# The last batch's layers 2 and 3 rebuilt as a dedicated tail: transposed adjacency held in the score ring, four PSUM accumulators, direct hand-over of the last attention blocks

A Trainium2 kernel in raw Bass, reviewed for correctness before it was run.

## The reference

~~~python
import numpy as np
import jax
import jax.numpy as jnp
def _softmax(x, axis=-1):
    return jax.nn.softmax(x, axis=axis)
def _gelu(x):
    return jax.nn.gelu(x, approximate=True)
def _silu(x):
    return jax.nn.silu(x)
def _sigmoid(x):
    return jax.nn.sigmoid(x)
def _layernorm(x, axis=-1, eps=1e-5):
    m = jnp.mean(x, axis=axis, keepdims=True)
    v = jnp.var(x, axis=axis, keepdims=True)
    return (x - m) / jnp.sqrt(v + eps)
def _scatter_add(tgt, idx, src, axis=0):
    return tgt.at[idx].add(src)
def _segment_sum(src, seg, n):
    return jax.ops.segment_sum(src, seg, n)
kernel_name = 'mk_adj_resnorm_d4_adj_128_1881da'
def setup_inputs(seed: int = 0):
    np.random.seed(seed)
    _w = jnp.asarray
    def _rec_inputs():
        import jax
        import jax.numpy as jnp
        _gk = jax.random.key(seed)
        x = -0.0005207 + 1.001 * jax.random.normal(jax.random.fold_in(_gk, 1), (8, 2048, 128), jnp.float32)
        _w = (1.0 + jnp.arange(2048, dtype=jnp.float32)) ** -0.5
        _w = _w / _w.mean()
        _pij = jnp.clip(0.015625 * _w[:, None] * _w[None, :], 0.0, 1.0)
        _a = jax.random.uniform(jax.random.fold_in(_gk, 2), (8, 2048, 2048)) < _pij
        _a = jnp.logical_or(_a, jnp.swapaxes(_a, -1, -2))
        _a = jnp.logical_or(_a, jnp.eye(2048, dtype=bool))
        _af = _a.astype(jnp.float32)
        _af = _af * jax.random.uniform(jax.random.fold_in(_gk, 3), (8, 2048, 2048), jnp.float32, 0.05, 1)
        adj = _af
        return x, adj
    x, adj = _rec_inputs()
    def _L0_gnn_setup():
        import jax, jax.numpy as jnp
        import numpy as np
        key = jax.random.key(seed)
        k1, k2, k3 = jax.random.split(key, 3)
        B, N, F_in, F_out = (8, 2048, 128, 128)
        x = jax.random.normal(k1, (B, N, F_in), dtype=jnp.float32)
        adj = jax.random.uniform(k2, (B, N, N), dtype=jnp.float32)
        W = jax.random.normal(k3, (F_out, F_in), dtype=jnp.float32) * (1.0 / np.sqrt(F_in))
        b = jnp.zeros((F_out,), dtype=jnp.float32)
        return {'x': x, 'adj': adj, 'W': W, 'b': b}
    _L0_gnn_all = _L0_gnn_setup()
    _L0_gnn_in = {k: v for k, v in _L0_gnn_all.items() if k in ('W', 'b', )}
    del _L0_gnn_all
    def _L1_gnn_setup():
        import jax, jax.numpy as jnp
        import numpy as np
        B, T, IN_CH, OUT_CH = (4, 512, 128, 128)
        NEG_INF = -1e+22
        key = jax.random.key(seed)
        kx, ka, kq, kk, kp = jax.random.split(key, 5)
        x = jax.random.normal(kx, (B, T, IN_CH), dtype=jnp.float32)
        adj = jax.random.normal(ka, (B, T, T), dtype=jnp.float32)
        s_qk = float(np.sqrt(6.0 / (IN_CH + OUT_CH)))
        WQ = jax.random.uniform(kq, (IN_CH, OUT_CH), jnp.float32, -s_qk, s_qk)
        WK = jax.random.uniform(kk, (IN_CH, OUT_CH), jnp.float32, -s_qk, s_qk)
        s_p = float(np.sqrt(6.0 / (OUT_CH + 1)))
        p = jax.random.uniform(kp, (OUT_CH,), jnp.float32, -s_p, s_p)
        return {'x': x, 'adj': adj, 'WQ': WQ, 'WK': WK, 'p': p}
    _L1_gnn_all = _L1_gnn_setup()
    _L1_gnn_in = {k: v for k, v in _L1_gnn_all.items() if k in ('WQ', 'WK', 'p', )}
    del _L1_gnn_all
    def _L2_gnn_setup():
        import jax, jax.numpy as jnp
        import numpy as np
        B, N, F_IN, F_OUT = (8, 4096, 128, 128)
        key = jax.random.key(seed)
        k1, k2, k3, k4 = jax.random.split(key, 4)
        stdv = 1.0 / np.sqrt(F_OUT)
        inputs = jax.random.normal(k1, (B, N, F_IN), dtype=jnp.float32)
        adj = jax.random.uniform(k2, (B, N, N), dtype=jnp.float32)
        weight = jax.random.uniform(k3, (F_IN, F_OUT), minval=-stdv, maxval=stdv, dtype=jnp.float32)
        bias = jax.random.uniform(k4, (F_OUT,), minval=-stdv, maxval=stdv, dtype=jnp.float32)
        return {'input': inputs, 'adj': adj, 'weight': weight, 'bias': bias}
    _L2_gnn_all = _L2_gnn_setup()
    _L2_gnn_in = {k: v for k, v in _L2_gnn_all.items() if k in ('weight', 'bias', )}
    del _L2_gnn_all
    def _L3_gnn_setup():
        import jax, jax.numpy as jnp
        import numpy as np
        B, N, DIN, DOUT = (8, 2048, 128, 128)
        key = jax.random.key(seed)
        k1, k2, k3, k4 = jax.random.split(key, 4)
        x = jax.random.normal(k1, (B, N, DIN), dtype=jnp.float32)
        adj = jax.random.uniform(k2, (B, N, N), dtype=jnp.float32)
        W = jax.random.normal(k3, (DIN, DOUT), dtype=jnp.float32) / np.sqrt(DIN)
        b = jax.random.normal(k4, (DOUT,), dtype=jnp.float32) * 0.01
        return {'x': x, 'adj': adj, 'W': W, 'b': b}
    _L3_gnn_all = _L3_gnn_setup()
    _L3_gnn_in = {k: v for k, v in _L3_gnn_all.items() if k in ('W', 'b', )}
    del _L3_gnn_all
    return {
        "x": x,
        "adj": adj,
        "L0_gnn_W": _L0_gnn_in["W"],
        "L0_gnn_b": _L0_gnn_in["b"],
        "L1_gnn_WQ": _L1_gnn_in["WQ"],
        "L1_gnn_WK": _L1_gnn_in["WK"],
        "L1_gnn_p": _L1_gnn_in["p"],
        "L2_gnn_weight": _L2_gnn_in["weight"],
        "L2_gnn_bias": _L2_gnn_in["bias"],
        "L3_gnn_W": _L3_gnn_in["W"],
        "L3_gnn_b": _L3_gnn_in["b"],
    }
def reference(x, adj, L0_gnn_W, L0_gnn_b, L1_gnn_WQ, L1_gnn_WK, L1_gnn_p, L2_gnn_weight, L2_gnn_bias, L3_gnn_W, L3_gnn_b):
    import jax
    import jax.numpy as jnp
    def _L0_gnn_ref(x, adj, W, b):
        import jax, jax.numpy as jnp
        import numpy as np
        N = adj.shape[-1]
        adj = adj + jnp.eye(N, dtype=adj.dtype)
        d_inv_sqrt = jnp.sum(adj, axis=-1) ** (-0.5)
        adj_norm = d_inv_sqrt[:, :, None] * adj * d_inv_sqrt[:, None, :]
        out = jnp.einsum('bnm,bmf->bnf', adj_norm, x)
        out = jnp.einsum('bnf,of->bno', out, W) + b
        return out
    def _L1_gnn_ref(x, adj, WQ, WK, p):
        import jax, jax.numpy as jnp
        import numpy as np
        B, T, IN_CH, OUT_CH = (4, 512, 128, 128)
        NEG_INF = -1e+22
        mask = jnp.where(adj > 0, jnp.float32(0.0), jnp.float32(NEG_INF))
        q = x @ WQ
        k = x @ WK
        h = jax.nn.relu(q[:, None, :, :] + k[:, :, None, :])
        score = jnp.einsum('bijd,d->bij', h, p)
        att = jax.nn.softmax(score + mask, axis=-1)
        return jnp.matmul(att, x)
    def _L2_gnn_ref(input, adj, weight, bias):
        import jax, jax.numpy as jnp
        import numpy as np
        B, N, F_IN, F_OUT = (8, 4096, 128, 128)
        support = jnp.einsum('bnf,fo->bno', input, weight)
        n = adj.shape[-1]
        adj_post = adj + jnp.eye(n, dtype=adj.dtype)
        deg_inv_sqrt = jnp.sum(jnp.abs(adj_post), axis=-1) ** (-0.5)
        norm_adj = adj_post * deg_inv_sqrt[:, :, None] * deg_inv_sqrt[:, None, :]
        out = jnp.einsum('bnm,bmo->bno', norm_adj, support)
        return out + bias
    def _L3_gnn_ref(x, adj, W, b):
        import jax, jax.numpy as jnp
        import numpy as np
        B, N, DIN, DOUT = (8, 2048, 128, 128)
        degree = jnp.sum(adj, axis=2)
        d_norm = 1.0 / jnp.sqrt(degree + 1e-08)
        adj_norm = d_norm[:, :, None] * adj * d_norm[:, None, :]
        support = jnp.einsum('bnm,bmd->bnd', adj_norm, x)
        return support @ W + b
    x = _layernorm(x + _L0_gnn_ref(x, adj, L0_gnn_W, L0_gnn_b), axis=-1)
    x = _layernorm(x + _L1_gnn_ref(x, adj, L1_gnn_WQ, L1_gnn_WK, L1_gnn_p), axis=-1)
    x = _layernorm(x + _L2_gnn_ref(x, adj, L2_gnn_weight, L2_gnn_bias), axis=-1)
    x = _layernorm(x + _L3_gnn_ref(x, adj, L3_gnn_W, L3_gnn_b), axis=-1)
    return x
_drawn_inputs = setup_inputs
def setup_inputs(seed=0):
    import zlib
    import numpy as np
    out = dict(_drawn_inputs(seed))
    spreads = {'L0_gnn_b': (0.0, 0.1)}
    factors = {'L3_gnn_b': 6.047}
    for name, (base, spread) in spreads.items():
        noise = np.random.default_rng([zlib.crc32(name.encode()), seed]).standard_normal(out[name].shape)
        drawn = base * np.exp(spread * noise) if base else spread * noise
        out[name] = jnp.asarray(drawn.astype(out[name].dtype))
    for name, factor in factors.items():
        out[name] = (out[name] * factor).astype(out[name].dtype)
    return out
~~~

## The kernel before

This version passed the check below.

Parts that the change does not touch are left out, as marked.

~~~python
import concourse.bass as bass
from concourse import mybir
from contextlib import ExitStack
import numpy as np
F32 = mybir.dt.float32
F16 = mybir.dt.float16
BF16 = mybir.dt.bfloat16
I32 = mybir.dt.int32
ALU = mybir.AluOpType
ACT = mybir.ActivationFunctionType
AX = mybir.AxisListType
P = 128
BANK = 512
QUAD = 32
EPS = 1e-5
NEG_INF = -1e22
FLOAT_EXPONENT = 0x7F800000
HIGH_11_BITS = -(1 << 13)
UP = 8192.0
NORM_BOUND = 1.01 * P
def halves(words):
    return words.bitcast(F16).rearrange("p (n e) -> p n e", e=2)
def build(nc, x, adj, w0, b0, wq, wk, p, w2, b2, w3, b3, out):
    B, N, D = x.shape
    T = N // P
    CHUNKS = N // BANK
    PER = BANK // P
    STEPS = T // PER
    GROUPS = QUAD
    assert D == P and T % 2 == 0 and B > 2
    N_ACT = 12
    KIND = ["D"] * GROUPS
    for a in range(N_ACT):
        KIND[(a * GROUPS + GROUPS - 2) // N_ACT] = "A"
    N_OF = {k: KIND.count(k) for k in "AD"}
    RANK = [KIND[:g].count(KIND[g]) for g in range(GROUPS)]
    assert N_OF["A"] == N_ACT
    RING = 2
    assert N_OF["A"] % RING == 0 and N_OF["D"] % RING == 0
    HALF = N // 2
    HALF_TILES = T // 2
    UNITS = 2 * T
    PIECES = 4
    RAWS = 4
    AHEAD = 1
    PLACES = T * GROUPS
    SLOTS = [0, 6, 10, 14, 18, 23, 28]
    EVICT = {0: 4, 6: 9, 10: 13, 14: 17, 18: 22, 23: 27, 28: 31}
    SUM_UNIT = {0: 3, 6: 8, 10: 12, 14: 16, 18: 21, 23: 25, 28: 33}
    BLOCK, STEP_SHIFT = {"layer2": 2, "layer3": 6, "layer0": 10}, 8
    PIECES_AT = {-4: [0, 1], 0: [2], 2: [3], 6: [4], 10: [5], 15: [6, 7, 8], 20: [9, 10, 11], 24: [12, 13, 14], 25: [15]}
    SELF_AT, TURNED_AT, PROJECT_AT, SUM_AT, ROOT_AT, NORM_OUT_AT, STORE_AT = 15, 28, 28, 31, 33, 37, 38
    SCALE_AT = {"layer2": [-17, -14, -11, -8], "layer3": [-5, -3, -1, 11], "layer0": [-5, -3, -1, 16]}
    BIAS_AT, FIRST_LOAD_AT = 25, -8
    QK = {"turn": 47, "copy": 50, "q": 52, "q_out": 55, "k": 56, "q_store": 57, "q_split": 59, "k_out": 60,
          "q_high": 62, "k_store": 62, "q_pair_store": 63, "k_split": 68, "k_high": 70, "k_pair_store": 71}
    X1_AT, X2_AT, X0_AT = 35, 40, 45
    DIAG_AT, DEGREE_AT, DIS_AT, KEEP_AT = 9 * GROUPS - 16, 9 * GROUPS + 8, 9 * GROUPS + 9, 11 * GROUPS + 9
    adj_turned = nc.dram_tensor("adj_turned", (B * STEPS * T, P, BANK), F32, kind="Internal").ap()
    x2_kept = nc.dram_tensor("x2_kept", (B * T, P, D), F32, kind="Internal").ap()
    q_kept = nc.dram_tensor("q_kept", (B, P, N), F32, kind="Internal").ap()
    q_pair_kept = nc.dram_tensor("q_pair_kept", (B, P, N), F32, kind="Internal").ap()
    k_kept = nc.dram_tensor("k_kept", (B * T, P, P), F32, kind="Internal").ap()
    k_pair_kept = nc.dram_tensor("k_pair_kept", (B * T, P, P), F32, kind="Internal").ap()
    with ExitStack() as ctx:
        def sb(name, shape, dt=F32):
            return ctx.enter_context(nc.sbuf_tensor(name, shape, dt))
        def sem(name):
            return ctx.enter_context(nc.semaphore(name))
        big = sb("big", [P, 8 * RING, N])
# ... lines 71 to 79 left out
        att_turned = sb("att_turned", [P, 2, BANK])
        y_turned = sb("y_turned", [P, BANK])
        unread = y_turned[:].bitcast(BF16)
        ident = sb("ident", [P, P])
        w_sb = {n: sb("w_" + n, [P, P]) for n in ("layer0", "q", "k", "layer2", "layer3")}
        bias = {n: sb("bias_" + n, [P, P]) for n in ("layer0", "layer2", "layer3")}
        def q_of(b):
            return q_bufs[b % 2][:]
        def pairs_of(b):
            return pair_bufs[b % 2][:]
        def scaled(c):
            return q_bufs[c % 2][:].rearrange("p (t f) -> p t f", f=D)
        def raw(c):
            return pair_bufs[c % 2][:, 0:HALF]
        def stage(c):
            return pair_bufs[c % 2][:, HALF:N]
        def x1_turned(c):
            return raw(c)[:, 0:BANK]
        def q_new(c):
            return raw(c)[:, BANK:2 * BANK]
        k_new = x1_turned
        def high(c):
            return stage(c)[:, 0:BANK]
        def pair_new(c):
            return stage(c)[:, BANK:2 * BANK]
# ... lines 105 to 140 left out
        score = ctx.enter_context(nc.psum_tensor("score", [P, CHUNKS, BANK], F32))
        turn = [ctx.enter_context(nc.psum_tensor(f"turn{i}", [P, BANK], F32)) for i in range(2)]
        acc = [ctx.enter_context(nc.psum_tensor(f"acc{i}", [P, BANK], F32)) for i in range(2)]
# ... lines 144 to 162 left out
        first_turned_stored = sem("first_turned_stored")
        turn_full = [sem(f"turn{k}_full") for k in range(2)]
        turn_free = [sem(f"turn{k}_free") for k in range(2)]
        diag_loaded = sem("diag_loaded")
        degree_step = sem("degree_step")
        degrees_ready = sem("degrees_ready")
        roots_ready = sem("roots_ready")
        gx_loaded = [sem(f"gx{s}_loaded") for s in range(STEPS)]
        gs_ready = sem("gs_ready")
        biased = sem("biased")
        piece_loaded = [sem(f"piece{k}_loaded") for k in range(PIECES)]
        piece_used = sem("piece_used")
        layer_turned = sem("layer_turned")
        layer_projected = sem("layer_projected")
        layer_summed = sem("layer_summed")
        stats_ready = sem("stats_ready")
        moments_ready = sem("moments_ready")
        variance_ready = sem("variance_ready")
        rstd_ready = sem("rstd_ready")
        layer_output = sem("layer_output")
        out_stored = sem("out_stored")
        high_ready = sem("high_ready")
        low_written = sem("low_written")
        high_written = sem("high_written")
        q_stored = sem("q_stored")
# ... lines 188 to 216 left out
        TURN_AT = {6: 0, 10: 1, 14: 2, 18: 3}
        COPY_IN = {10: 0, 13: 1, 18: 2, 23: 3}
        MULTIPLY_AT = {10: 0, 14: 1, 18: 2, 23: 3}
        MASK_AT, EXP_AT, OUTPUT_AT = 24, 5, 6
        MASK_LOAD_AT, K_LOAD_AT = 19, 21
        def masked_at(t):
            return (1, 2)
        POOL_ROWS = [(1, 2), (1, 3)]
# ... lines 225 to 230 left out
        SUM_ROW = ((SUM_AT + STEP_SHIFT - 1) % GROUPS, 3)
# ... lines 232 to 237 left out
        LENT_ROWS = [(18, 3), (7, 3)]
# ... lines 239 to 245 left out
        OPENING, FIRST, LAST, CLOSING = -2, -1, B - 2, B - 1
# ... lines 247 to 294 left out
        MIDDLE = 0
        USES = {c: turn_uses(c) for c in (OPENING, FIRST, MIDDLE, LAST, CLOSING)}
# ... lines 297 to 323 left out
            return b * STEPS + s
        def roots_before(c):
            return c * 5 + 8
        def scored(n):
            return n * N_OF[KIND[-1]] + RING
        def flat(tiles):
            return tiles.rearrange("p t f -> p (t f)")
        def first_raw(u):
            return (q_bufs, pair_bufs)[u % RAWS // 2][1][:, u % 2 * HALF:(u % 2 + 1) * HALF]
        def first_turned(u, k):
            m = u % 2 * HALF_TILES + k * PER
            return big[:, m:m + PER, u // 2 * P:(u // 2 + 1) * P]
        def turned_four(k):
            return turn[k][:].rearrange("p (j n) -> p j n", n=P)
        @block.sync
        def _(sp):
            sp.dma_start(w_raw, w0).then_inc(w0_loaded, 16)
            for n, v in (("q", wq), ("k", wk), ("layer2", w2), ("layer3", w3)):
                sp.dma_start(w_sb[n][:], v).then_inc(weights_loaded, 16)
            sp.dma_start(p_col[:], p.rearrange("(d a) -> d a", a=1)).then_inc(weights_loaded, 16)
            for n, v in (("layer0", b0), ("layer2", b2), ("layer3", b3)):
                sp.dma_start(bias[n][:], v.rearrange("(a d) -> a d", a=1).broadcast_to([P, D])) \
                    .then_inc(weights_loaded, 16)
            rows = adj.rearrange("b (t p) m -> (b t) p m", p=P)
            nodes = x.rearrange("b (t p) f -> b p t f", p=P)
# ... lines 349 to 359 left out
            def load_raw(c, u):
                b = c + 2
                if u == 0:
# ... lines 363 to 365 left out
                    if not one_of(c, FIRST):
                        sp.wait_ge(rows_ready["D"], (c + 1) * (T * N_OF["D"]))
                        sp.wait_ge(pool_row_ready, pool_rows(c, 0))
                        sp.wait_ge(pool_sum_row_ready, sum_rows(c, 0))
# ... lines 370 to 441 left out
            def side(c, place):
# ... lines 443 to 463 left out
                for name, s in steps_at(c, place, STORE_AT):
                    if name == "layer3":
                        sp.wait_ge(layer_output, step_of(c, "layer3", s) + 1)
                        sp.dma_start(out[c, s * BANK:(s + 1) * BANK, :].rearrange("(t p) f -> p t f", p=P),
                                     gx[:, s * PER:(s + 1) * PER, :]).then_inc(out_stored, 16)
                if "layer2" in side_layers(c):
                    if place == X1_AT and not one_of(c, CLOSING):
# ... lines 471 to 485 left out
                    sp.wait_ge(turn_full[0], u - RAWS + 1)
                    sp.wait_ge(turn_full[1], u - RAWS + 1)
                    sp.wait_ge(raw_summed, u - RAWS + 1)
                    sp.wait_ge(raw_abs_summed, u - RAWS + 1)
                sp.dma_start(first_raw(u), half_rows(0, u)).then_inc(first_raw_loaded[u % RAWS], 16)
            def load_q(c):
                sp.wait_ge(q_stored, qk_step(c + 1, STEPS) * 16)
                sp.wait_ge(piece_used, piece_of(c - 1, "layer0", STEPS - 1, T, AHEAD))
                sp.dma_start(q_of(c + 1), q_kept[c + 1]).then_inc(q_loaded, 16)
                sp.wait_ge(k_stored, qk_step(c + 1, STEPS) * 16)
                sp.wait_ge(pair_stored, split_of(c + 1, STEPS, 0) * 16)
                sp.dma_start(pairs_of(c + 1), q_pair_kept[c + 1]).then_inc(q_pair_loaded, 16)
            def attention(c):
                for place in range(PLACES):
                    t, g = divmod(place, GROUPS)
                    before = not one_of(c, FIRST) or t > 0
                    side(c, place)
                    if g == MASK_LOAD_AT:
                        if before:
                            sp.wait_ge(turn_full[0], weight_use(c * T + (T + t - 1), CHUNKS - 1) + 1)
                        sp.dma_start(att[:], rows[block_of(c, t)]).then_inc(mask_loaded, 16)
                    if g == K_LOAD_AT:
                        if t + 1 < T:
                            load_k(c, t + 1)
                        elif not one_of(c, LAST):
                            load_k(c + 1, 0)
                            load_q(c + 1)
                    if block_of(c, t) > 1 and g == OUTPUT_AT + 1:
                        store_x2(block_of(c, t) - 2, t % 2)
            sp.dma_start(diag[:], diagonals[0], allow_slow_non_contiguous=True).then_inc(diag_loaded, 16)
            for u in range(RAWS):
                first_raw_load(u)
# ... lines 518 to 524 left out
            for m in range(T):
                sp.dma_start(turned_rows[:, m:STEPS * T:T, :], big[:, m, :].rearrange("p (s n) -> p s n", n=BANK)) \
                    .then_inc(first_turned_stored, 16)
            for place in range(PLACES):
                side(OPENING, place)
            keep_x1(FIRST)
            load_k(FIRST, 0)
            load_q(FIRST)
            attention(FIRST)
            for c in range(B - 2):
                attention(c)
            attention(LAST)
            for m in (B * T - 2, B * T - 1):
                store_x2(m, m % 2)
            for place in range(PLACES):
                side(CLOSING, place)
            sp.wait_ge(out_stored, B * STEPS * 16 + AHEAD)
        @block.gpsimd
        def _(pool):
            pool.memset(ident[:], 0.0).then_inc(ident_cleared, 1)
            pool.wait_ge(ident_cleared, 1)
            pool.affine_select(out=ident[:], in_=ident[:], compare_op=ALU.not_equal, fill=1.0, base=0,
                               pattern=[[-1, P]], channel_multiplier=1).then_inc(ident_ready, 1)
            pool.wait_ge(minus_half_ready, 1)
            pool.wait_ge(bound_ready, 2)
            pool.tensor_tensor(bound, bound2, plus_half, ALU.pow).then_inc(bound_ready, 1)
            def layer_root(c, name, s):
                n = step_of(c, name, s) + 1
                pool.wait_ge(moments_ready, n)
                pool.tensor_scalar(var_eps[:], moments[:, :, 1], EPS, None, ALU.add).then_inc(variance_ready, 1)
                pool.wait_ge(variance_ready, n)
                pool.tensor_tensor(rstd[:], var_eps[:], minus_half[:, 0:PER], ALU.pow).then_inc(rstd_ready, 1)
            def att_root(m):
                pool.wait_ge(att_moments_ready, m + 1)
                pool.tensor_scalar(att_var[:], att_mom[:, 1:2], EPS, None, ALU.add).then_inc(att_variance_ready, 1)
                pool.wait_ge(att_variance_ready, m + 1)
                pool.tensor_tensor(att_rstd[:], att_var[:], minus_half[:, 0:1], ALU.pow).then_inc(att_rstd_ready, 1)
            def row(c, t, g, u):
                n = block_of(c, t)
                pool.wait_ge(rows_ready["D"], n * N_OF["D"] + RANK[g] + 1)
                pool.wait_ge(q_pair_loaded, (c + 2) * 16)
                pool.wait_ge(k_loaded[t % 2], (c + 1) * (T // 2 * 32) + (t // 2 * 32 + 32))
                pool.wait_ge(rows_used["D"], n * N_OF["D"] + (RANK[g] + 1))
                pool.tensor_scalar(ring["D"][:, RANK[g] % RING * 4 + u, :], pairs_of(c + 1), 3.0e38,
                                   k_pair_cols[:, t % 2, QUAD * u + g:QUAD * u + g + 1], ALU.min, ALU.max) \
                    .then_inc(pool_row_ready, 1)
            def sum_row(c, t):
                g, u = SUM_ROW
                n = block_of(c, t)
                for name, s in sums_at(c, t):
                    pool.wait_ge(sum_begun, step_of(c, name, s) + 1)
                pool.wait_ge(q_pair_loaded, (c + 2) * 16)
                pool.wait_ge(k_loaded[t % 2], (c + 1) * (T // 2 * 32) + (t // 2 * 32 + 32))
                pool.wait_ge(rows_used["D"], n * N_OF["D"] + (RANK[g] + 1))
                pool.tensor_scalar(ring["D"][:, RANK[g] % RING * 4 + u, :], pairs_of(c + 1), 3.0e38,
                                   k_pair_cols[:, t % 2, QUAD * u + g:QUAD * u + g + 1], ALU.min, ALU.max) \
# ... lines 581 to 590 left out
            def keep_roots(c):
                pool.wait_ge(roots_ready, roots_before(c) + (1 if one_of(c, LAST) else 4))
                pool.tensor_copy(dis_use[:], dis_hold[:]).then_inc(roots_ready, 1)
            def side(c, place):
                for name, s in steps_at(c, place, ROOT_AT):
                    layer_root(c, name, s)
# ... lines 597 to 610 left out
                            att_root(block_of(c, t) - 2)
                    if g == SUM_ROW[0] and has_sum_row(c, t):
                        sum_row(c, t)
                    side(c, place)
            for place in range(PLACES):
                side(OPENING, place)
            attention(FIRST)
            for c in range(B - 2):
                attention(c)
            attention(LAST)
            for m in (B * T - 2, B * T - 1):
                att_root(m)
            for place in range(PLACES):
                side(CLOSING, place)
        @block.scalar
        def _(act):
            act.wait_ge(weights_loaded, 16 * 8)
            act.wait_ge(windows_cleared, 2)
            nc.scalar.activation(p_abs[:], p_col[:], ACT.Abs).then_inc(p_split, 1)
            nc.scalar.activation(p_sign[:], p_col[:], ACT.Sign).then_inc(p_split, 1)
            act.wait_ge(w0_turned, 1)
            nc.scalar.activation(w_sb["layer0"][:], score[:, 0, 0:P], ACT.Copy).then_inc(w0_ready, 1)
            act.wait_ge(w0_ready, 1)
            def first_unit(u):
                act.wait_ge(first_raw_loaded[u % RAWS], u // RAWS * 16 + 16)
                if u > 0:
# ... lines 637 to 639 left out
                act.wait_ge(turn_full[1], u + 1)
                nc.scalar.activation(first_turned(u, 1), turned_four(1), ACT.Copy).then_inc(turn_free[1], 1)
            def copy_unit(c, u, k):
                if k == 0:
# ... lines 644 to 647 left out
                act.wait_ge(turn_full[1], turn_use(c, ("unit", u, k)) + 1)
                nc.scalar.activation(stage(c)[:, k * BANK:(k + 1) * BANK], turn[1][:], ACT.Copy).then_inc(turn_free[1], 1)
            def sum_unit(c, u):
                act.wait_ge(raw_loaded, unit_of(c + 1, u) * 16 + 16)
# ... lines 652 to 654 left out
                if turned_steps is not None:
                    act.wait_ge(layer_projected, turned_steps)
                act.wait_ge(raw_abs_summed, unit_of(c + 2, u))
                nc.scalar.activation(unread, raw(c), ACT.Copy,
# ... lines 659 to 709 left out
            def copy_weights(m, cc):
                act.wait_ge(turn_full[0], weight_use(m, cc) + 1)
                nc.scalar.activation(att_turned[:, cc % 2, :], turn[0][:], ACT.Copy).then_inc(turn_free[0], 1)
            def attention(c):
                for place in range(PLACES):
# ... lines 715 to 720 left out
                    if KIND[g] == "A":
                        if RANK[g] == 0:
                            if t == 0:
                                act.wait_ge(q_loaded, (c + 2) * 16)
                                if one_of(c, FIRST):
                                    act.wait_ge(first_turned_stored, T * 16)
                                    act.wait_ge(piece_used, STEPS * T + AHEAD)
                            act.wait_ge(k_loaded[t % 2], (c + 1) * (T // 2 * 32) + (t // 2 * 32 + 32))
                        act.wait_ge(rows_used["A"], n * N_OF["A"] + (RANK[g] + 1))
                        for u in range(P // QUAD):
                            if before and u == 1 and g in COPY_IN:
# ... lines 732 to 734 left out
                            ins = nc.scalar.activation(ring["A"][:, RANK[g] % RING * 4 + u, :], q_of(c + 1), ACT.Relu,
                                                       bias=k_cols[:, t % 2, QUAD * u + g:QUAD * u + g + 1])
                        ins.then_inc(rows_ready["A"], 1)
            for u in range(UNITS):
                first_unit(u)
            for place in range(PLACES):
                side(OPENING, place)
            attention(FIRST)
            for c in range(B - 2):
                attention(c)
            attention(LAST)
            exponentials(B * T)
            for cc in range(CHUNKS):
                copy_weights(B * T - 1, cc)
            for place in range(PLACES):
                side(CLOSING, place)
        @block.vector
        def _(dve):
            nc.vector.memset(sign_window[:], 0.0).then_inc(windows_cleared, 1)
            nc.vector.memset(unit_window[:], 0.0).then_inc(windows_cleared, 1)
            nc.vector.memset(plus_half, 0.5)
            nc.vector.memset(ones, 1.0)
            nc.vector.memset(minus_half[:], -0.5).then_inc(minus_half_ready, 1)
            dve.wait_ge(windows_cleared, 2)
            dve.wait_ge(p_split, 2)
            dve.wait_ge(ident_ready, 1)
            dve.wait_ge(weights_loaded, 16 * 8)
            dve.wait_ge(minus_half_ready, 1)
# ... lines 763 to 766 left out
            for i in range(2):
                ins = nc.vector.tensor_scalar(norm2[:, i:i + 1], acc[i][:, 0:1], NORM_BOUND, None, ALU.mult)
            ins.then_inc(bound_ready, 1)
            dve.wait_ge(bound_ready, 1)
            nc.vector.tensor_tensor(bound2, norm2[:, 0:1], norm2[:, 1:2], ALU.max).then_inc(bound_ready, 1)
# ... lines 772 to 790 left out
            def degrees(c):
# ... lines 792 to 796 left out
                nc.vector.tensor_tensor(deg_abs, abs_part[:, 0, :], abs_part[:, 1, :], ALU.add)
                nc.vector.tensor_scalar(diag_one[:], diag[:], 1.0, None, ALU.add).then_inc(degree_step, 1)
                dve.wait_ge(degree_step, b * 3 + 1)
                nc.vector.tensor_scalar(deg_sum[:, 0, :], deg, 1.0, None, ALU.add)
# ... lines 801 to 808 left out
                dve.wait_ge(degree_step, b * 3 + 3)
                nc.vector.tensor_tensor(deg_sum[:, 1, :], deg_abs, diag_more, ALU.add) \
                    .then_inc(degrees_ready, 1)
            def scale_nodes(c, name, s):
                if name == "layer3":
                    dve.wait_ge(layer_output, step_of(c, "layer2", s) + 1)
                else:
                    dve.wait_ge(gx_loaded[s], gx_loads(c, name) * 16)
                if name == "layer0":
                    dve.wait_ge(roots_ready, 3 if one_of(c, OPENING) else roots_before(c) + 4)
                else:
                    dve.wait_ge(roots_ready, roots_before(LAST) + 2 if one_of(c, CLOSING) else roots_before(c))
                if not one_of(c, OPENING):
                    dve.wait_ge(piece_used, piece_of(c, name, 0, 0, AHEAD))
                if name == "layer2":
                    dve.wait_ge(rows_ready["A"], (c + 1) * (T * N_OF["A"]))
                tiles = slice(s * PER, (s + 1) * PER)
                nc.vector.tensor_tensor(scaled(c)[:, tiles, :], gx[:, tiles, :],
                                        dis[name][:, tiles].unsqueeze(2).broadcast_to([P, PER, D]), ALU.mult) \
                    .then_inc(gs_ready, 1)
            def add_bias(c, name, s):
                dve.wait_ge(gs_ready, layer_of(c, name) * STEPS + STEPS)
                tiles = slice(s * PER, (s + 1) * PER)
                nc.vector.tensor_tensor(gx[:, tiles, :], gx[:, tiles, :],
                                        bias[name][:].rearrange("p (a f) -> p a f", a=1).broadcast_to([P, PER, D]),
                                        ALU.add).then_inc(biased, 1)
            def biases(c, place):
                for name, s in steps_at(c, place, BIAS_AT):
                    add_bias(c, name, s)
            def sum_layer(c, name, s):
                n = step_of(c, name, s) + 1
                dve.wait_ge(biased, n)
                dve.wait_ge(layer_projected, n)
                for j in range(PER):
                    t = s * PER + j
                    ins = nc.vector.scalar_tensor_tensor(out=gx[:, t, :], in0=acc[0][:, j * P:(j + 1) * P],
                                                         scalar=dis[name][:, t:t + 1], in1=gx[:, t, :],
                                                         op0=ALU.mult, op1=ALU.add)
                    if j == 0:
                        ins.then_inc(sum_begun, 1)
                ins.then_inc(layer_summed, 1)
                dve.wait_ge(layer_summed, n)
                for j in range(PER):
                    ins = nc.vector.bn_stats(stats[:, j, :], gx[:, s * PER + j, :])
                ins.then_inc(stats_ready, 1)
                dve.wait_ge(stats_ready, n)
                if n > 1:
                    dve.wait_ge(layer_output, n - 1)
                for j in range(PER):
                    ins = nc.vector.bn_aggr(moments[:, j, :], stats[:, j, :])
                ins.then_inc(moments_ready, 1)
            def norm_layer(c, name, s):
                dve.wait_ge(rstd_ready, step_of(c, name, s) + 1)
                for j in range(PER):
                    t = s * PER + j
                    ins = nc.vector.tensor_scalar(gx[:, t, :], gx[:, t, :], moments[:, j, 0:1], rstd[:, j:j + 1],
                                                  ALU.subtract, ALU.mult)
                ins.then_inc(layer_output, 1)
            def split(c, s, i):
                b = c + 2
# ... lines 869 to 881 left out
                nc.vector.tensor_tensor(low, (src, high(c))[i], (high(c), src)[i], ALU.subtract).then_inc(low_written, 1)
            def side(c, place):
                for name in side_layers(c):
                    for s in range(STEPS):
# ... lines 886 to 901 left out
            def masked_scores(n):
                dve.wait_ge(mask_ready, n)
                for cc in range(CHUNKS):
                    if cc < CHUNKS - 1:
                        dve.wait_ge(bank_scored, n * (CHUNKS - 1) + (cc + 2 - CHUNKS))
                    else:
                        dve.wait_ge(rows_used[KIND[-1]], scored(n))
                    part = att[:, cc * BANK:(cc + 1) * BANK]
                    nc.vector.tensor_tensor_reduce(out=part, in0=score[:, cc, :], in1=part,
                                                   scale=1.0, scalar=-3.0e38, op0=ALU.add, op1=ALU.max,
                                                   accum_out=bank_max[:, cc:cc + 1]).then_inc(scores_read, 1)
                dve.wait_ge(scores_read, n * CHUNKS + CHUNKS)
                nc.vector.tensor_reduce(neg_max[:], bank_max[:], AX.X, ALU.max, negate=True).then_inc(neg_max_ready, 1)
            def norm_inputs(m):
                b, t = divmod(m, T)
                dve.wait_ge(exp_ready, m + 1)
                nc.vector.reciprocal(row_inv[:], row_sum[:, m % 2:m % 2 + 1]).then_inc(row_inv_ready, 1)
                dve.wait_ge(row_inv_ready, m + 1)
                dve.wait_ge(x2_stored[t % 2], b * (T // 2 * 16) + (t // 2 * 16 + AHEAD))
                dve.wait_ge(acc_full, m + 1)
                nc.vector.scalar_tensor_tensor(out=att_pre[:, t % 2, :], in0=acc[0][:, 0:D], scalar=row_inv[:],
                                               in1=x1[:, t, :], op0=ALU.mult, op1=ALU.add).then_inc(acc_free, 1)
                dve.wait_ge(acc_free, m + 1 + AHEAD)
                nc.vector.bn_stats(att_stats[:], att_pre[:, t % 2, :]).then_inc(att_stats_ready, 1)
                dve.wait_ge(att_stats_ready, m + 1)
                dve.wait_ge(att_output, m + AHEAD)
                nc.vector.bn_aggr(att_mom[:], att_stats[:]).then_inc(att_moments_ready, 1)
            def att_out(m):
                t = m % T
                dve.wait_ge(att_rstd_ready, m + 1)
                nc.vector.tensor_scalar(att_pre[:, t % 2, :], att_pre[:, t % 2, :],
                                        att_mom[:, 0:1], att_rstd[:], ALU.subtract, ALU.mult).then_inc(att_output, 1)
            def attention(c):
                for place in range(PLACES):
                    t, g = divmod(place, GROUPS)
                    before = t > 0 or not one_of(c, FIRST)
                    n = block_of(c, t)
                    if has_norm(c, t) and g == OUTPUT_AT:
                        att_out(n - 2)
                    if g == MASK_AT:
                        mask(n)
                    side(c, place)
                    for h, u in lent_rows(c, t):
                        if h == g:
                            dve.wait_ge(rows_used["A"], n * N_OF["A"] + (RANK[g] + 1))
                            nc.vector.tensor_scalar(ring["A"][:, RANK[g] % RING * 4 + u, :], pairs_of(c + 1),
                                                    k_pair_cols[:, t % 2, QUAD * u + g:QUAD * u + g + 1],
                                                    None, ALU.max).then_inc(lent_row_ready, 1)
                    if KIND[g] == "D":
                        if RANK[g] == 0:
                            if t == 0:
                                dve.wait_ge(q_pair_loaded, (c + 2) * 16)
                                if one_of(c, FIRST):
                                    dve.wait_ge(first_turned_stored, T * 16)
                                    dve.wait_ge(piece_used, STEPS * T + AHEAD)
                            dve.wait_ge(k_loaded[t % 2], (c + 1) * (T // 2 * 32) + (t // 2 * 32 + 32))
                        dve.wait_ge(rows_used["D"], n * N_OF["D"] + (RANK[g] + 1))
                        for u in range(P // QUAD):
                            if before and u > 0 and (g, u) == masked_at(t):
# ... lines 961 to 968 left out
                            ins = nc.vector.tensor_scalar(ring["D"][:, RANK[g] % RING * 4 + u, :], pairs_of(c + 1),
                                                          k_pair_cols[:, t % 2, QUAD * u + g:QUAD * u + g + 1],
                                                          None, ALU.max)
                        ins.then_inc(rows_ready["D"], 1)
            for u in range(UNITS):
                first_unit(u)
            for place in range(PLACES):
                side(OPENING, place)
            attention(FIRST)
            for c in range(B - 2):
                attention(c)
            attention(LAST)
            masked_scores(B * T)
            for m in (B * T - 2, B * T - 1):
                norm_inputs(m)
                att_out(m)
            for place in range(PLACES):
                side(CLOSING, place)
        @block.tensor
        def _(pe):
            for k in range(2):
                pe.sem_inc(turn_free[k], AHEAD)
                pe.sem_inc(x2_stored[k], AHEAD)
            for ahead in (layer_turned, acc_free, att_output, out_stored, piece_used):
                pe.sem_inc(ahead, AHEAD)
            for kind in "AD":
                pe.sem_inc(rows_used[kind], RING)
            pe.sem_inc(scores_read, CHUNKS)
            pe.wait_ge(ident_ready, 1)
            pe.wait_ge(w0_loaded, 16)
            nc.tensor.transpose(score[:, 0, 0:P], w_raw, ident[:]).then_inc(w0_turned, 1)
            pe.wait_ge(w0_ready, 1)
            pe.wait_ge(weights_loaded, 16 * 8)
            pe.wait_ge(squares_ready, 2)
            pe.wait_ge(minus_half_ready, 1)
            for i in range(2):
                ins = nc.tensor.matmul(acc[i][:, 0:2], squares[:, i, :], ones, start=True, stop=True)
            ins.then_inc(norms_ready, 1)
            pe.wait_ge(scale_ready, 1)
            def turn_four(k, src):
                for j in range(PER):
                    ins = nc.tensor.transpose(turn[k][:, j * P:(j + 1) * P], src(j), ident[:])
                ins.then_inc(turn_full[k], 1)
            def first_unit(u):
                pe.wait_ge(first_raw_loaded[u % RAWS], u // RAWS * 16 + 16)
# ... lines 1014 to 1021 left out
            def add_piece(c, name, s, i):
                n = piece_of(c, name, s, i)
                if i == 0:
                    pe.wait_ge(layer_turned, step_of(c, name, s) + AHEAD)
                if s == 0 and i % PER == 0:
                    pe.wait_ge(gs_ready, layer_of(c, name) * STEPS + i // PER + 1)
# ... lines 1028 to 1092 left out
            def score_rows(c, t, g):
# ... lines 1094 to 1102 left out
                for cc in range(CHUNKS):
# ... lines 1104 to 1118 left out
                    if g == GROUPS - 1 and cc < CHUNKS - 1:
                        ins.then_inc(bank_scored, 1)
                ins.then_inc(rows_used[kind], 1)
            def attention(c):
                for place in range(PLACES):
# ... lines 1124 to 1138 left out
            for place in range(PLACES):
                side(OPENING, place)
            attention(FIRST)
            for c in range(B - 2):
                attention(c)
            attention(LAST)
            pe.wait_ge(exp_ready, B * T)
            turn_weights(B * T - 1, 0)
            for cc in range(CHUNKS):
                if cc + 1 < CHUNKS:
                    turn_weights(B * T - 1, cc + 1)
                weigh(B * T - 1, cc)
            for place in range(PLACES):
                side(CLOSING, place)
_INS = ["x", "adj", "L0_gnn_W", "L0_gnn_b", "L1_gnn_WQ", "L1_gnn_WK", "L1_gnn_p", "L2_gnn_weight", "L2_gnn_bias",
        "L3_gnn_W", "L3_gnn_b"]
_OUTS = [((8, 2048, 128), "float32")]
def kernel(**inputs):
    import numpy as _np
    import concourse.bacc as _bacc
    from concourse import mybir as _mybir
    from concourse.bass_utils import run_bass_kernel_spmd as _run
    nc = _bacc.Bacc("TRN2", target_bir_lowering=False, num_devices=1)
    arrays, args = {}, []
    for name in _INS:
        a = _np.ascontiguousarray(inputs[name])
        arrays[f"in_{name}_dram"] = a
        args.append(nc.dram_tensor(f"in_{name}_dram", a.shape, _mybir.dt.from_np(a.dtype), kind="ExternalInput").ap())
    for i, (shape, dtype) in enumerate(_OUTS):
        dt = _mybir.dt.from_np(_np.dtype(dtype))
        args.append(nc.dram_tensor(f"out_{i}_dram", shape, dt, kind="ExternalOutput").ap())
# ... lines 1170 to 1174 left out
~~~

## The change

After the last attention pass the score ring is free, so the tail loads the whole transposed adjacency of the last batch into `big` once and uses it for both layer 2 and layer 3. The four `score` banks accumulate the four node steps, projections alternate between `acc[0]` and `acc[1]`, and each engine runs a short explicit sequence in place of walking `side(CLOSING, place)`. The last two attention blocks are normalised straight into `gx`, and the other fourteen are prefetched from `x2_kept` during the last pass. Layer 3 starts on its first tiles while layer 2 is still being normalised.

~~~diff
--- before.py
+++ after.py
@@ -54,8 +54,9 @@
     BIAS_AT, FIRST_LOAD_AT = 25, -8
     QK = {"turn": 47, "copy": 50, "q": 52, "q_out": 55, "k": 56, "q_store": 57, "q_split": 59, "k_out": 60,
           "q_high": 62, "k_store": 62, "q_pair_store": 63, "k_split": 68, "k_high": 70, "k_pair_store": 71}
     X1_AT, X2_AT, X0_AT = 35, 40, 45
+    LAST_X2_AT = (T - 1) * GROUPS + 20
     DIAG_AT, DEGREE_AT, DIS_AT, KEEP_AT = 9 * GROUPS - 16, 9 * GROUPS + 8, 9 * GROUPS + 9, 11 * GROUPS + 9
     adj_turned = nc.dram_tensor("adj_turned", (B * STEPS * T, P, BANK), F32, kind="Internal").ap()
     x2_kept = nc.dram_tensor("x2_kept", (B * T, P, D), F32, kind="Internal").ap()
     q_kept = nc.dram_tensor("q_kept", (B, P, N), F32, kind="Internal").ap()
@@ -88,8 +89,10 @@
         def pairs_of(b):
             return pair_bufs[b % 2][:]
         def scaled(c):
             return q_bufs[c % 2][:].rearrange("p (t f) -> p t f", f=D)
+        def last_scaled(name):
+            return scaled({"layer2": B, "layer3": B - 1}[name])
         def raw(c):
             return pair_bufs[c % 2][:, 0:HALF]
         def stage(c):
             return pair_bufs[c % 2][:, HALF:N]
@@ -171,8 +174,9 @@
         gs_ready = sem("gs_ready")
         biased = sem("biased")
         piece_loaded = [sem(f"piece{k}_loaded") for k in range(PIECES)]
         piece_used = sem("piece_used")
+        last_turned_loaded = [[sem(f"last_turned{s}_{k}_loaded") for k in range(STEPS)] for s in range(STEPS)]
         layer_turned = sem("layer_turned")
         layer_projected = sem("layer_projected")
         layer_summed = sem("layer_summed")
         stats_ready = sem("stats_ready")
@@ -332,8 +336,10 @@
             return (q_bufs, pair_bufs)[u % RAWS // 2][1][:, u % 2 * HALF:(u % 2 + 1) * HALF]
         def first_turned(u, k):
             m = u % 2 * HALF_TILES + k * PER
             return big[:, m:m + PER, u // 2 * P:(u // 2 + 1) * P]
+        def last_turned(s, tiles):
+            return big[:, tiles, s * BANK:(s + 1) * BANK]
         def turned_four(k):
             return turn[k][:].rearrange("p (j n) -> p j n", n=P)
         @block.sync
         def _(sp):
@@ -494,13 +500,22 @@
                 sp.dma_start(q_of(c + 1), q_kept[c + 1]).then_inc(q_loaded, 16)
                 sp.wait_ge(k_stored, qk_step(c + 1, STEPS) * 16)
                 sp.wait_ge(pair_stored, split_of(c + 1, STEPS, 0) * 16)
                 sp.dma_start(pairs_of(c + 1), q_pair_kept[c + 1]).then_inc(q_pair_loaded, 16)
+            def load_last_x2():
+                sp.wait_ge(out_stored, (B - 1) * (STEPS * 16) + AHEAD)
+                for i in range(2):
+                    sp.wait_ge(x2_stored[i], (B - 1) * (T // 2 * 16) + (T // 2 - 1) * 16 + AHEAD)
+                for s in range(STEPS):
+                    tiles = slice(s * PER, min((s + 1) * PER, T - 2))
+                    sp.dma_start(gx[:, tiles, :], x2_nodes[B - 1, :, tiles, :]).then_inc(gx_loaded[s], 16)
             def attention(c):
                 for place in range(PLACES):
                     t, g = divmod(place, GROUPS)
                     before = not one_of(c, FIRST) or t > 0
                     side(c, place)
+                    if one_of(c, LAST) and place == LAST_X2_AT:
+                        load_last_x2()
                     if g == MASK_LOAD_AT:
                         if before:
                             sp.wait_ge(turn_full[0], weight_use(c * T + (T + t - 1), CHUNKS - 1) + 1)
                         sp.dma_start(att[:], rows[block_of(c, t)]).then_inc(mask_loaded, 16)
@@ -533,12 +548,19 @@
             attention(FIRST)
             for c in range(B - 2):
                 attention(c)
             attention(LAST)
-            for m in (B * T - 2, B * T - 1):
-                store_x2(m, m % 2)
-            for place in range(PLACES):
-                side(CLOSING, place)
+            for kind in "DA":
+                sp.wait_ge(rows_used[kind], B * T * N_OF[kind] + RING)
+            for s in range(STEPS):
+                for k in range(STEPS):
+                    first = ((B - 1) * STEPS + s) * T + k * PER
+                    sp.dma_start(last_turned(s, slice(k * PER, (k + 1) * PER)), turned_rows[:, first:first + PER, :]) \
+                        .then_inc(last_turned_loaded[s][k], 16)
+            for s in range(STEPS):
+                sp.wait_ge(layer_output, step_of(CLOSING, "layer3", s) + 1)
+                sp.dma_start(out[B - 1, s * BANK:(s + 1) * BANK, :].rearrange("(t p) f -> p t f", p=P),
+                             gx[:, s * PER:(s + 1) * PER, :]).then_inc(out_stored, 16)
             sp.wait_ge(out_stored, B * STEPS * 16 + AHEAD)
         @block.gpsimd
         def _(pool):
             pool.memset(ident[:], 0.0).then_inc(ident_cleared, 1)
@@ -619,10 +641,11 @@
                 attention(c)
             attention(LAST)
             for m in (B * T - 2, B * T - 1):
                 att_root(m)
-            for place in range(PLACES):
-                side(CLOSING, place)
+            for name in ("layer2", "layer3"):
+                for s in range(STEPS):
+                    layer_root(CLOSING, name, s)
         @block.scalar
         def _(act):
             act.wait_ge(weights_loaded, 16 * 8)
             act.wait_ge(windows_cleared, 2)
@@ -745,10 +768,17 @@
             attention(LAST)
             exponentials(B * T)
             for cc in range(CHUNKS):
                 copy_weights(B * T - 1, cc)
-            for place in range(PLACES):
-                side(CLOSING, place)
+            def turn_last(name, s):
+                n = step_of(CLOSING, name, s)
+                act.wait_ge(layer_projected, n - 1)
+                act.wait_ge(piece_used, piece_of(CLOSING, name, s, T, AHEAD) if name == "layer2" else
+                            piece_of(CLOSING, name, 0, STEPS * (T - PER) + (s + 1) * PER, AHEAD))
+                nc.scalar.activation(att_turned[:, s % 2, :], score[:, s, :], ACT.Copy).then_inc(layer_turned, 1)
+            for name in ("layer2", "layer3"):
+                for s in range(STEPS):
+                    turn_last(name, s)
         @block.vector
         def _(dve):
             nc.vector.memset(sign_window[:], 0.0).then_inc(windows_cleared, 1)
             nc.vector.memset(unit_window[:], 0.0).then_inc(windows_cleared, 1)
@@ -817,18 +847,21 @@
                 if name == "layer0":
                     dve.wait_ge(roots_ready, 3 if one_of(c, OPENING) else roots_before(c) + 4)
                 else:
                     dve.wait_ge(roots_ready, roots_before(LAST) + 2 if one_of(c, CLOSING) else roots_before(c))
-                if not one_of(c, OPENING):
+                if not one_of(c, OPENING) and (c, name) != (CLOSING, "layer3"):
                     dve.wait_ge(piece_used, piece_of(c, name, 0, 0, AHEAD))
-                if name == "layer2":
+                if (c, name) == (CLOSING, "layer3"):
+                    dve.wait_ge(rows_ready["A"], B * (T * N_OF["A"]))
+                elif name == "layer2" and not one_of(c, CLOSING):
                     dve.wait_ge(rows_ready["A"], (c + 1) * (T * N_OF["A"]))
                 tiles = slice(s * PER, (s + 1) * PER)
-                nc.vector.tensor_tensor(scaled(c)[:, tiles, :], gx[:, tiles, :],
+                nodes = last_scaled(name) if one_of(c, CLOSING) else scaled(c)
+                nc.vector.tensor_tensor(nodes[:, tiles, :], gx[:, tiles, :],
                                         dis[name][:, tiles].unsqueeze(2).broadcast_to([P, PER, D]), ALU.mult) \
                     .then_inc(gs_ready, 1)
             def add_bias(c, name, s):
-                dve.wait_ge(gs_ready, layer_of(c, name) * STEPS + STEPS)
+                dve.wait_ge(gs_ready, layer_of(c, name) * STEPS + s + 1)
                 tiles = slice(s * PER, (s + 1) * PER)
                 nc.vector.tensor_tensor(gx[:, tiles, :], gx[:, tiles, :],
                                         bias[name][:].rearrange("p (a f) -> p a f", a=1).broadcast_to([P, PER, D]),
                                         ALU.add).then_inc(biased, 1)
@@ -840,9 +873,9 @@
                 dve.wait_ge(biased, n)
                 dve.wait_ge(layer_projected, n)
                 for j in range(PER):
                     t = s * PER + j
-                    ins = nc.vector.scalar_tensor_tensor(out=gx[:, t, :], in0=acc[0][:, j * P:(j + 1) * P],
+                    ins = nc.vector.scalar_tensor_tensor(out=gx[:, t, :], in0=acc[s % 2 if one_of(c, CLOSING) else 0][:, j * P:(j + 1) * P],
                                                          scalar=dis[name][:, t:t + 1], in1=gx[:, t, :],
                                                          op0=ALU.mult, op1=ALU.add)
                     if j == 0:
                         ins.then_inc(sum_begun, 1)
@@ -925,12 +958,12 @@
                 nc.vector.bn_stats(att_stats[:], att_pre[:, t % 2, :]).then_inc(att_stats_ready, 1)
                 dve.wait_ge(att_stats_ready, m + 1)
                 dve.wait_ge(att_output, m + AHEAD)
                 nc.vector.bn_aggr(att_mom[:], att_stats[:]).then_inc(att_moments_ready, 1)
-            def att_out(m):
+            def att_out(m, to=None):
                 t = m % T
                 dve.wait_ge(att_rstd_ready, m + 1)
-                nc.vector.tensor_scalar(att_pre[:, t % 2, :], att_pre[:, t % 2, :],
+                nc.vector.tensor_scalar(att_pre[:, t % 2, :] if to is None else to, att_pre[:, t % 2, :],
                                         att_mom[:, 0:1], att_rstd[:], ALU.subtract, ALU.mult).then_inc(att_output, 1)
             def attention(c):
                 for place in range(PLACES):
                     t, g = divmod(place, GROUPS)
@@ -978,13 +1011,28 @@
             for c in range(B - 2):
                 attention(c)
             attention(LAST)
             masked_scores(B * T)
-            for m in (B * T - 2, B * T - 1):
-                norm_inputs(m)
-                att_out(m)
-            for place in range(PLACES):
-                side(CLOSING, place)
+            dve.wait_ge(out_stored, (B - 1) * (STEPS * 16) + AHEAD)
+            norm_inputs(B * T - 2)
+            att_out(B * T - 2, gx[:, T - 2, :])
+            for s in range(STEPS - 1):
+                scale_nodes(CLOSING, "layer2", s)
+            norm_inputs(B * T - 1)
+            for s in range(STEPS - 1):
+                add_bias(CLOSING, "layer2", s)
+            att_out(B * T - 1, gx[:, T - 1, :])
+            dve.wait_ge(att_output, B * T + AHEAD)
+            scale_nodes(CLOSING, "layer2", STEPS - 1)
+            add_bias(CLOSING, "layer2", STEPS - 1)
+            for s in range(STEPS):
+                sum_layer(CLOSING, "layer2", s)
+                norm_layer(CLOSING, "layer2", s)
+                scale_nodes(CLOSING, "layer3", s)
+                add_bias(CLOSING, "layer3", s)
+            for s in range(STEPS):
+                sum_layer(CLOSING, "layer3", s)
+                norm_layer(CLOSING, "layer3", s)
         @block.tensor
         def _(pe):
             for k in range(2):
                 pe.sem_inc(turn_free[k], AHEAD)
@@ -1147,10 +1195,47 @@
             for cc in range(CHUNKS):
                 if cc + 1 < CHUNKS:
                     turn_weights(B * T - 1, cc + 1)
                 weigh(B * T - 1, cc)
-            for place in range(PLACES):
-                side(CLOSING, place)
+            def last_pieces(name, s, tiles):
+                if name == "layer2":
+                    pe.wait_ge(scores_read, B * T * CHUNKS + s + 1)
+                else:
+                    pe.wait_ge(layer_turned, step_of(CLOSING, "layer2", s) + 1 + AHEAD)
+                for i in tiles:
+                    if i % PER == 0:
+                        pe.wait_ge(gs_ready, layer_of(CLOSING, name) * STEPS + i // PER + 1)
+                        pe.wait_ge(last_turned_loaded[s][i // PER], 16)
+                    if name == "layer2" and i == T - 1:
+                        for j in range(PER):
+                            nc.tensor.matmul(score[:, s, j * P:(j + 1) * P], last_scaled(name)[:, s * PER + j, :],
+                                             ident[:], start=False, stop=False)
+                    nc.tensor.matmul(score[:, s, :], last_scaled(name)[:, i, :], last_turned(s, i),
+                                     start=(i == 0), stop=(i == T - 1)).then_inc(piece_used, 1)
+            def last_project(name, s):
+                n = step_of(CLOSING, name, s)
+                pe.wait_ge(layer_turned, n + 1 + AHEAD)
+                pe.wait_ge(layer_summed, n - 1)
+                pe.wait_ge(acc_free, B * T + AHEAD)
+                for j in range(PER):
+                    ins = nc.tensor.matmul(acc[s % 2][:, j * P:(j + 1) * P], att_turned[:, s % 2, j * P:(j + 1) * P],
+                                           w_sb[name][:], start=True, stop=True)
+                ins.then_inc(layer_projected, 1)
+            for s in range(STEPS):
+                last_pieces("layer2", s, range(PER))
+                if s > 0:
+                    last_project("layer2", s - 1)
+                last_pieces("layer2", s, range(PER, T))
+            last_pieces("layer3", 0, range(PER))
+            last_project("layer2", STEPS - 1)
+            last_pieces("layer3", 0, range(PER, T - PER))
+            for s in range(1, STEPS):
+                last_pieces("layer3", s, range(T - PER))
+            for s in range(STEPS):
+                last_pieces("layer3", s, range(T - PER, T))
+                if s > 0:
+                    last_project("layer3", s - 1)
+            last_project("layer3", STEPS - 1)
 _INS = ["x", "adj", "L0_gnn_W", "L0_gnn_b", "L1_gnn_WQ", "L1_gnn_WK", "L1_gnn_p", "L2_gnn_weight", "L2_gnn_bias",
         "L3_gnn_W", "L3_gnn_b"]
 _OUTS = [((8, 2048, 128), "float32")]
 def kernel(**inputs):
~~~

## The check

The check is the build for the chip, then a run in the instruction-level simulator with its race detector on. The run must end, and the outputs must be finite and agree with the reference within bounds. The ways it can end:

A. it passes
B. a data race: two accesses to the same memory (SBUF, PSUM or DRAM) that nothing orders, a PSUM bank conflict among them
C. a semaphore race: a wait that different increments can meet, or an increment or clear that is not ordered with a wait and can change what the wait sees
D. deadlock or hang: instructions wait on each other for ever, whether the build finds the cycle, the simulator stops, or the run times out
E. NaN or inf turns up in an output or on the way
F. wrong values: finite, but they differ from the reference by more than the check allows
G. a read of memory that was never written or still holds another tile's data, or an access out of bounds
H. the build refuses the kernel: no space, an operand or instruction that the hardware rules do not allow, or a check of the builder such as low-precision accumulation
I. the chip stops the program with an error

## The review, before the run

Constants: B=8, T=16, STEPS=PER=CHUNKS=4, RING=2, AHEAD=1, LAST=6, CLOSING=7. Let b be `step_of(CLOSING, "layer2", 0)`.

**`big`.** The last readers are the score matmuls. SP waits `rows_used[kind] >= B * T * N_OF[kind] + RING` for both kinds, which is the final value (RING from `sem_inc`, then one per group). PE has by then waited for every ring writer. Each of the 16 loads has its own semaphore, and PE waits at every `i % PER == 0`; every range used starts on a multiple of 4. The source rows `((B-1)*STEPS+s)*T + k*PER` match the layout used at the first store. Batch 7's turned rows were already read back for layer 0 in pass 5, so SP should have waited for those stores, although that code is not shown.

**`gx`.** `load_last_x2` runs at place 500. Pass 6's last output store is issued near place 350, and `out_stored` must reach 7·64+1=449, the full count. `x2_stored[i]` must reach 7·128+7·16+1; block 13 is stored at place 487, so all fourteen stores are issued before the wait. Step 3 loads tiles 12:14 only. Tiles 14 and 15 come from `att_out(..., gx[...])`, after DVE has waited for the same 449. `scale_nodes` of step 3 follows `att_output >= 129`, reached by the last `att_out`.

**Dropped x2 stores.** `norm_inputs(126)` and `norm_inputs(127)` need 7·128+7·16+1 per parity, which blocks 12 and 13 supply. Nothing reads blocks 14 and 15 of `x2_kept` for batch 7.

**Scaled nodes.** Layer 2 uses `q_bufs[0]`. Its last readers were pass 6's pieces, covered by `piece_used`. Layer 3 uses `q_bufs[1]`, which ACT reads as `q_of(7)`; the wait on `rows_ready["A"] >= B * (T * N_OF["A"])` covers that.

**`score` banks.** `scores_read` starts at 4 and ends at 516. The wait `B * T * CHUNKS + s + 1` is 513 to 516, bank by bank. Layer 3 re-enters bank s only after `layer_turned` for layer 2 step s. Open groups sit in separate banks, so by the Trainium skill's page on PSUM one group's start flag cannot clear another's bits. The identity matmuls fall between `i=0` (start) and `i=15` (stop), when all four scaled groups are ready.

**`piece_used` against ACT.** Layer 2 runs in order, so step s ends at (s+1)·16. Layer 3 does 4·12 pieces, then four per step, which equals `STEPS * (T - PER) + (s + 1) * PER`.

**`att_turned`, `acc`.** Rewriting `att_turned[s%2]` needs `layer_projected >= n-1`, meaning step n-2 is done. For the first two steps, `piece_used` comes after the last `weigh` on the in-order PE. Projection n needs `layer_summed >= n-1`, so the same-parity bank has been read. `acc_free >= 129` covers `norm_inputs(127)`. DVE reads the matching `acc[s % 2]`.

**Deadlock walk.** Layer 3's first four tiles need `scale_nodes("layer3", 0)`, hence projection 0 of layer 2, issued during layer 2 step 1. `last_project("layer2", 3)` needs sums 0 and 1, whose projections are already issued. Tiles 4 to 11 need sums 1 and 2, also issued. Tiles 12 to 15 need projection 3, which precedes them. Layer 3's projections need sums up to n-2 only. The pool roots follow the order of DVE's moments. No cycle.

**`add_bias`.** The weaker wait `+ s + 1` affects every pass, but it writes only the tiles that scale s read. DVE increments `gs_ready` in order.

**Statistics buffers.** `bn_aggr` waits `layer_output >= n-1`, so `moments`, `var_eps` and `rstd` are not overwritten early.

**Numerics, space.** The same fp32 products are summed, with self loops only in layer 2. No SBUF or PSUM is added. Sixteen semaphores are, against a total not fully visible.

The least trusted places are the parts not shown: `gx_loads(CLOSING, "layer2")`, the linearity of `piece_of`, and the store waits for batch 7's turned rows. The earlier version's passing tail and the visible call sites support all three.

A 85%, B 5%, C 2%, D 3%, E 0.5%, F 2%, G 0.5%, H 1.5%, I 0.5%
Forecast: A

## The result

The version passed the check. It also gave the right result on a Trainium2 chip.

## Which parts matter

Each of these was run through the same check:

- the change without its part at lines 503 to 540 (from `if g == MASK_LOAD_AT:`) of the kernel before: deadlocked ("DeadlockException: Deadlock detected! / simulate(): machine quiescent with 18 timeline(s) still parked — deadlock: /   core 0 I-165562: parked on SemWait { wait: SyncWait { sync_type: semaphore, id: 135, ant_name: Some("gs_ready"), wait_mode: sem_ge_imm, wait_value: Some(89), wait_reg: None }, receive_overhead_ns: 12 }")
- the change without its part at lines 929 to 1152 (from `def att_out(m):`) of the kernel before: deadlocked ("DeadlockException: Deadlock detected! / simulate(): machine quiescent with 42 timeline(s) still parked — deadlock: /   core 0 I-165319: parked on DeviceAcquire { device: Engine { engine: PE, component: WAIT_STAGE }, role: OTHER, parts: DeviceParts { mask: 65535, mode: 0 } }")

## Why

The version passed the check with the race detector on and gave the right result on a Trainium2 chip. The orderings below are read from the code and agree with that pass.

**Prefetch into `gx`.** SP reaches `LAST_X2_AT` at place 15·32+20 = 500. The loads wait for `out_stored` at 7·64+1 = 449, so the previous batch's output stores have finished reading `gx`. They then wait for each `x2_stored[i]` at 7·128+7·16+1 = 1009. That counts seven stores per parity, tiles 0 to 13, and the last is issued at place 487. Tiles 14 and 15 of this batch are no longer stored, so a wait for eight per parity would never be met (not run). The slice `min((s + 1) * PER, T - 2)` leaves those two tiles to `att_out(..., gx[...])`.

**Scaled nodes.** `last_scaled` puts layer 2 in `q_bufs[0]` and layer 3 in `q_bufs[1]`. DVE scales layer 3 step 0 while PE may still be reading all sixteen layer 2 tiles for a later step. With `scaled(c)` for both, they would share `q_bufs[1]`, and the dropped `piece_used` wait would leave a race (not run). Layer 3's wait for `rows_ready["A"]` orders its write after ACT's last read of `q_of(7)`.

**`big`.** SP waits for `rows_used[kind]` to reach `B * T * N_OF[kind] + RING`, its final value, before any load. Each of the sixteen loads has its own semaphore, so a count of 16 can only mean that load.

**`score` banks.** `scores_read` starts at 4 and ends at 4+128·4 = 516. PE's wait of 513+s admits bank s once DVE has read it for the last time. Layer 3 re-enters bank s after ACT's copy, through `layer_turned`. The four open layer 3 groups lie in four banks. By the Trainium skill's PSUM page a group's first matmul clears written bits across its whole bank, so two open groups in one bank could have lost a partial sum.

**`acc` and `att_turned`.** CLOSING layer 2 begins at step 88, taking 8·3 layers in all with this one next to last. Projection n waits for n−1 sums, so from the tail's third step on, step n−2, the last user of the same `acc[s % 2]`, has been read; before that, the wait on `acc_free` covers the last attention block's use of `acc[0]`. `turn_last` waits for n−1 projections, which frees `att_turned[s % 2]` likewise; for its first two steps the wait on `piece_used` follows the last `weigh` on PE. DVE selects the same accumulator by `s % 2`; keeping 0 there would read the wrong bank on odd steps (not run).

**Layer 3 counts.** PE issues 4·12 early pieces and then four per step. ACT's `STEPS * (T - PER) + (s + 1) * PER` matches that, while the usual per-step count would not.

**What the partial runs decide.** Without the SP part, the call to `load_last_x2` and SP's new tail disappear, and the run parks on `gs_ready` at 89. That is 22·4+1, PE's first `gs_ready` wait in `last_pieces("layer2", 0, ...)`. Its producer on DVE is `scale_nodes(CLOSING, "layer2", 0)`, which waits for `gx_loaded[0]`.

In the old SP order, `store_x2` for blocks 126 and 127 precedes `side(CLOSING, place)`. On the new DVE, `att_out(B * T - 1, ...)` comes after that `scale_nodes`. The likely cycle is SP held at the store of block 127, DVE waiting for a load behind it, and PE waiting for DVE. The bodies of `store_x2` and the `gx` load are not printed, so this is inference beyond the parked value.

Without the DVE and PE tails the run also deadlocked. Its message shows only something waiting to acquire PE's wait stage. It fits a PE walking the old `side(CLOSING, place)` while SP no longer does, but does not name what holds that stage.

So the SP part and the DVE and PE part each need the rest of the change; Pool's and ACT's tails were not dropped alone. No run isolates the relaxed `add_bias` wait, the buffer choice or any single count. `piece_of`, `gx_loads` and the stores of the turned adjacency rest on the pass.

## On a chip

The version also ran correctly on a Trainium2 chip, so its result there does not rest on the simulator alone. That run shows no margin: by the skill's PSUM page, two engines in one bank and quadrant at once raise an error, and colliding reads mostly return wrong data, so safety rests on the semaphore waits in the code and not on the timing seen. How many chip runs were made is not shown.

## The review in hindsight

The forecast was right. The deciding steps were the counts: 449 and 1009 for the prefetch, 513 to 516 for the `score` banks, 4·12 plus four per step for layer 3's pieces, and n−1 against n−2 for `acc` and `att_turned`. The deadlock walk through `last_project` and the layer 3 tile ranges also holds line by line.

One link is left unsaid, in liveness. The paragraph on the dropped x2 stores asks only whether anyone still counts or reads them. It does not note that `att_out(B * T - 1, ...)` now stands after `scale_nodes(CLOSING, "layer2", s)` for steps 0 to 2, so `gx` has to be loaded by something that does not wait for the last attention block. The run without the SP part stopped on that side of the hand-over, at `gs_ready` 89. The deadlock walk began later, at layer 3, and took layer 2's inputs from the `gx` paragraph, which had rightly found the fourteen stores issued ahead of the prefetch's wait.

## What to carry to other kernels

When one phase shared by several engines is replaced by a hand-written tail, check all engines' sequences as one unit: the two partial versions run here both deadlocked. For each first wait of the new tail, name the instruction that raises the semaphore and confirm that nothing ahead of it in its own engine's order waits, directly or through another engine, for something behind that first wait. Recount every wait whose increments were dropped or reordered, and keep accumulation groups that are open together in the same quadrant, each with its own start flag, in separate PSUM banks, since one start flag clears the bank's written bits in every quadrant its matmul writes.
